# A change to a kernel

A Trainium2 kernel in Tile. Each change is traced through the code before it is run; then its result is given, and at the end why.

## The inputs

The reference program's inputs, by name, type and shape:

~~~text
L0_attn_x: float32 [2, 2048, 512]
L0_attn_Wq: float32 [512, 2048]
L0_attn_Wk: float32 [512, 2048]
L0_attn_Wv: float32 [512, 2048]
L0_attn_Wa: float32 [512, 16]
L0_attn_ba: float32 [16]
L0_attn_Wb: float32 [512, 16]
L0_attn_bb: float32 [16]
L0_attn_Wg: float32 [512, 2048]
L0_attn_Wo: float32 [2048, 512]
L0_attn_qcw: float32 [2048, 4]
L0_attn_qcb: float32 [2048]
L0_attn_kcw: float32 [2048, 4]
L0_attn_kcb: float32 [2048]
L0_attn_vcw: float32 [2048, 4]
L0_attn_vcb: float32 [2048]
L0_attn_ln_w: float32 [128]
L0_attn_ln_b: float32 [128]
L0_ffn_topk_idx: int32 [2, 256, 4]
L0_ffn_topk_weight: float32 [2, 256, 4]
L0_ffn_gate_weight: float32 [16, 352, 512]
L0_ffn_up_weight: float32 [16, 352, 512]
L0_ffn_down_weight: float32 [16, 512, 352]
~~~

## The kernel

This version passes the check below. Parts that the changes do not touch are left out, as marked.

~~~python
from contextlib import ExitStack
from functools import partial
import concourse.bass as bass
import concourse.tile as tile
from concourse import mybir
from concourse._compat import with_exitstack
F32 = mybir.dt.float32
I32 = mybir.dt.int32
AF = mybir.ActivationFunctionType
E = mybir.EngineType
ALU = mybir.AluOpType
PSUM = bass.MemoryType.PSUM
DRAM = bass.MemoryType.DRAM
P = 128
NB, T, HID = 2, 2048, 512
H, D, KS = 16, 128, 4
# ... lines 17 to 22 stand in the diff
HG = 2
NP = H // HG
NHC = HG * NC
Q = 32
NQ = C // Q
NE, FI, TOPK, NFT = 16, 352, 4, 512
FT = [(0, 128), (128, 128), (256, 96)]
FC = NFT // P
NT = NFT * TOPK // P + NE - 1
EPS = 1e-5
DW = C + 1
K_LE, K_LT, K_GT, K_ONE, K_COL = range(5)
N_CONST = 5
@with_exitstack
def block_kernel(ctx, tc, x, wq, wk, wv, wg, wo, wa, wb, ba, bb, par, consts,
                 topk_idx, topk_w, ew0, ew1, ew2, ewd0, ewd1, out):
# ... lines 39 to 50 stand in the diff
    prm = cp.tile([P, 3 * H * (KS + 1) + 2], F32)
    nc.sync.dma_start(out=prm, in_=par)
    def tap(p, h, j):
        o = (p * H + h) * KS + j
        return prm[:, o:o + 1]
    def cbias(p, h):
        o = 3 * H * KS + p * H + h
        return prm[:, o:o + 1]
# ... lines 59 to 62 left out
    second = cp.tile([P, 1], F32)
# ... lines 64 to 69 left out
    bt = {}
    tw = cp.tile([P, FC * TOPK], F32)
    pos = cp.tile([P, FC * TOPK], I32)
    wrow = cp.tile([P, NT], I32)
# ... lines 74 to 80 stand in the diff
              for p in range(NP)] for b in range(NB)]
    bt_d = dp.tile([P, NC, H], F32, name="bt_d")
    oT_d = [[dp.tile([P, H, C], F32, name=f"oT_d{b}_{c}") for c in range(NC)] for b in range(NB)]
    y_d = dp.tile([NT * P, HID], F32, name="y_d")
    xn_d = dp.tile([NFT, HID], F32, name="xn_d")
    k_d = [[dp.tile([HG, P, BLK], F32, name=f"k_d{u}_{k}") for k in range(NBK)]
           for u in range(NB * NP)]
    aT_d = [dp.tile([P, NHC, C], F32, name=f"aT_d{u}") for u in range(NB * NP)]
    X_d = [dp.tile([2, HG, NQ, NC, Q * Q], F32, name=f"X_d{u}") for u in range(NB * NP)]
# ... lines 90 to 112 stand in the diff
    def load_w(pool, tag, w, h0, name):
        t = pool.tile([P, NKT, HG * D], F32, tag=tag, name=name, bufs=1)
        nc.sync.dma_start(out=t, in_=w[:, h0 * D:(h0 + HG) * D].rearrange("(k p) f -> p k f", p=P))
        return t
    def proj_part(ps, w, h, xt, ks):
# ... lines 118 to 127 stand in the diff
    def load_wk(u):
        if u < NB * NP and u not in wks:
            wks[u] = load_w(ap, "wk", wk, u % NP * HG, f"wk{u}")
    rows = {}
    def ask(u, blk, h):
        if u < NB * NP:
            rows[u, blk, h] = row = ap.tile([P, CB * DW], F32, tag="row", name="row")
            nc.sync.dma_start(
                out=row, in_=a_d[u // NP][u % NP * HG + h, blk * CB * DW:(blk + 1) * CB * DW]
                .partition_broadcast(P))
    def dec_start(u, blk, h):
        dec = ap.tile([P, CB, DW], F32, tag="decA", name="decA", bufs=2)
        for c in range(CB):
            ci, hh = blk * CB + c, u % NP * HG + h
            nc.scalar.activation(dec[:, c, :], unit, AF.Identity, scale=bt[u // NP][:, ci, hh:hh + 1])
        return dec
    def dec_run(dec, u, blk, h):
        flat, n = dec.rearrange("p c j -> p (c j)"), CB * DW
        i = nc.vector.tensor_tensor_scan(flat, rows.pop((u, blk, h)), flat, 0.0, ALU.mult, ALU.add)
        nc.sync.dma_start(out=dec_d[u // NP][u % NP][blk][:, h * n:(h + 1) * n], in_=flat)
        m = blk * HG + h + 1
        ask(u + m // (NBK * HG), m // HG % NBK, m % HG)
        return i
    def scores(ps, kt):
        for c in range(CB):
            a = kt[:, c * C:(c + 1) * C]
            nc.tensor.matmul(ps[:, c * C:(c + 1) * C], lhsT=a, rhs=a, start=True, stop=True)
    def put_a(ps, dec, u, blk, h):
        aT = ap.tile([P, CB, C], F32, tag="aTf", name="aTf", bufs=2)
        nc.vector.scalar_tensor_tensor(
            aT, ps.rearrange("p (c j) -> p c j", c=CB), -1.0 / D, dec[:, :, 0:C], ALU.mult, ALU.mult)
        o = h * NC + blk * CB
        nc.sync.dma_start(out=aT_d[u][:, o:o + CB, :], in_=aT)
    def begin_keys(u):
        load_wk(u)
        if u == NP:
            bt[1] = beta_of()
            nc.sync.dma_start(out=bt[1], in_=bt_d)
    def inverses(u):
        Y = ap.tile([P, Q, Q], F32, tag="Y", name="Y")
# ... lines 168 to 174 left out
        for j in range(1, Q - 1):
# ... lines 176 to 178 left out
            col, row = Y[:, 0:j, j:j + 1], Y[:, j:j + 1, j + 1:]
# ... lines 180 to 187 left out
        X = ap.tile([P, Q, Q], F32, tag="X", name="X")
        nc.gpsimd.tensor_copy(X, Y.rearrange("p j i -> p i j"))
        for s, t in enumerate((X, Y)):
            nc.sync.dma_start(out=X_d[u][s].rearrange("h g c e -> (h g c) e"),
# ... lines 192 to 209 stand in the diff
    blocks = [(u, blk) for u in range(NB * NP) for blk in range(NBK)]
# ... lines 211 to 217 stand in the diff
        if u not in ws:
            ws[u] = [load_w(bp, tag, w, u % NP * HG, f"{tag}{u}") for tag, w in WS]
        decs = bp.tile([P, HG, CB, DW], F32, tag="decB", name="decB")
        nc.sync.dma_start(
            out=decs, in_=dec_d[b][u % NP][blk].rearrange("p (h c j) -> p h c j", h=HG, c=CB))
        kt = bp.tile([P, HG, BLK], F32, tag="k", name="k")
        nc.sync.dma_start(out=kt, in_=k_d[u][blk].rearrange("h p t -> p h t"))
        qt = bp.tile([P, HG, BLK], F32, tag="q", name="q")
        qg = bp.tile([P, HG, BLK], F32, tag="qg", name="qg")
        have[n] = (decs, kt, qt, qg, [None] * HG, [])
    def load_ops(n):
        u, blk = blocks[n]
        op = ops[n % 2]
        for h in range(HG):
            hc = slice(h * NC + blk * CB, h * NC + (blk + 1) * CB)
            cc = slice(blk * CB, (blk + 1) * CB)
            def put(k, row, a, q=Q):
                nc.sync.dma_start(out=op[k][row:row + q, :, row:row + q], in_=a)
            def block(form, g):
                return X_d[u][form, h, g, cc, :].rearrange("c (i j) -> i c j", j=Q)
            for pr in range(2):
                lo, hi, row = 2 * pr, 2 * pr + 1, 64 * h + Q * (1 - pr)
                put("a32", row, aT_d[u][lo * Q:hi * Q, hc, hi * Q:(hi + 1) * Q])
                put("ihi", row, block(1, hi))
                nc.sync.dma_start(out=op["ilo"][row:row + Q], in_=block(0, lo))
            for g in range(2):
                row = 64 * h + Q * g
                col = Q * (2 - g)
                nc.sync.dma_start(out=op["top"][row:row + Q, :, col:col + Q], in_=block(0, g))
                put("bot", 64 * h + Q * g, block(1, 2 + g))
            put("a64", 64 * h, aT_d[u][0:64, hc, 64:C], 64)
    def gate_tile(n):
        g = have[n][-1]
# ... lines 251 to 270 stand in the diff
            return
# ... lines 272 to 280 stand in the diff
        if p == 0:
            nc.scalar.activation(qt[:, h, :], cv, AF.Silu)
            yield
            nc.gpsimd.tensor_tensor(qg[:, h, :], qt[:, h, :], gin, ALU.mult)
        else:
            vs[h] = bp.tile([P, BLK], F32, tag="v", name="v", bufs=4)
            nc.scalar.activation(vs[h], cv, AF.Silu)
    def key_item(u, blk, h, xts, later=None):
        b = u // NP
# ... lines 290 to 303 stand in the diff
        yield
        conv_sum(raw, cv, 1, h0 + h)
        yield
        kt = ap.tile([P, BLK], F32, tag="kf", name="kf", bufs=2)
        nc.scalar.activation(kt, cv, AF.Silu)
# ... lines 309 to 321 stand in the diff
                pass
    opp = ctx.enter_context(tc.tile_pool(name="ops", bufs=1))
    ops += [{k: opp.tile([P, CB, n], F32, tag=f"{k}{i}", name=f"{k}_{i}")
             for k, n in (("a32", C), ("ilo", Q), ("ihi", C), ("top", 3 * Q), ("bot", C), ("a64", C))}
# ... lines 326 to 329 left out
    with ExitStack() as es:
        pre = es.enter_context(tc.tile_pool(name="pre", bufs=1))
        cstf = pre.tile([P, N_CONST * P + 1], F32, tag="cst", name="cst")
        wab = pre.tile([P, NKT, 2 * H], F32, tag="wab", name="wab")
        nc.sync.dma_start(out=wab[:, :, 0:H], in_=wa.rearrange("(k p) h -> p k h", p=P))
        nc.sync.dma_start(out=wab[:, :, H:], in_=wb.rearrange("(k p) h -> p k h", p=P))
        bab = pre.tile([P, 2 * H], F32, tag="bab", name="bab")
# ... lines 337 to 342 stand in the diff
        def fetch(b, g):
            for i, tag in enumerate(("q", "qg")):
                t = bp.tile([P, 2, HID], F32, tag=tag, name="xin")
                for c in range(g * CB + 2 * i, g * CB + 2 * i + 2):
                    xins[b, c] = t[:, c % 2, :]
                    nc.sync.dma_start(out=xins[b, c], in_=x[b, c * C:(c + 1) * C, :])
        def moments(b, g):
            mv = np_.tile([P, CB, 2], F32, tag="mv", name="mv")
# ... lines 351 to 356 left out
            rs = np_.tile([P, CB], F32, tag="rs", name="rs")
# ... lines 358 to 367 left out
        def turned(b, c):
            g, i = divmod(c, CB)
            if b > 0:
                if i % 2 == 0:
                    xts[b, c] = half("xt", [P, NKT, 2 * C])
                else:
                    xts[b, c] = xts[b, c - 1]
# ... lines 375 to 382 stand in the diff
            for k in range(NKT):
                nc.tensor.transpose(pt[:, k * P:(k + 1) * P], xn[:, k * P:(k + 1) * P], ident)
            nc.scalar.copy(to, pt.rearrange("p (k t) -> p k t", k=NKT))
        def gated(b, c):
            to = turns.pop((b, c))
            if c == 0:
                psgs[b] = bank(ps_o, "o")
# ... lines 390 to 399 stand in the diff
            nc.vector.tensor_tensor(
                z, psgs.pop(b).rearrange("p (c h) -> p c h", c=NC),
                bass.AP(bab.tensor, bab.offset, [bab.ap[0], (0, NC), bab.ap[1]]), ALU.add)
            nc.vector.scalar_tensor_tensor(az, z, -1.0, z, ALU.mult, ALU.max)
# ... lines 404 to 422 left out
            def rows_of(s):
                pt = bank(ps_c, "c")
# ... lines 425 to 439 left out
            for name, m in (("in", K_LE), ("ex", K_LT), ("sf", K_GT), ("to", K_ONE)):
                pc = bank(ps_c, "c")
# ... lines 442 to 457 left out
            yield
        fetch(0, 0)
        begin_keys(0)
        nc.sync.dma_start(out=cstf, in_=consts[:, DW:])
# ... lines 462 to 467 stand in the diff
                if i not in kgen:
                    kgen[i] = key_item(*keyed[i], get_xT, later if i >= 8 else None)
                next(kgen[i], None)
        def saves():
# ... lines 472 to 474 left out
        with tc.manual_schedule(engines={E.PE, E.DVE, E.Activation, E.Pool}):
            moments(0, 0)
            for g in range(NBK):
                for c in range(g * CB, (g + 1) * CB):
                    scaled(0, c)
                    turned(0, c)
                    if c > 0:
                        gated(0, c - 1)
                    if c % CB == 1 and g + 1 < NBK:
# ... lines 484 to 489 stand in the diff
                    key_step(g - 1), key_step(g - 1)
            gated(0, NC - 1)
            d0, d1 = decays(0), decays(1)
            fetch(1, 0), fetch(1, 1)
# ... lines 494 to 500 left out
            key_step(2)
            drain(d0)
            scaled(1, 0), scaled(1, 1)
# ... lines 504 to 510 stand in the diff
                old = t - 3
                if t == 11:
                    loads(0)
                    firsts = [item(0, what, h, later)
                              for what, h in (("q", 0), ("v", 0), ("q", 1), ("v", 1), ("g", 0), ("g", 1))]
                if t == 11:
                    inv = inverses(0)
                    next(inv)
                p = firsts[t - 11] if 0 <= t - 11 < 6 else iter(())
                p1 = firsts[t - 12] if 0 <= t - 12 < 6 else iter(())
                if first:
# ... lines 522 to 528 stand in the diff
                    turned(1, n1 + 1)
                else:
                    next(d1, None)
# ... lines 532 to 537 left out
                put_a(pk, dec, *keyed[old])
                key_step(t)
                next(p1, None), next(p1, None)
# ... lines 541 to 546 stand in the diff
                    if n1 < NC:
                        scaled(1, n1), scaled(1, n1 + 1)
                    if n1 % CB and nxt + 1 < NBK:
# ... lines 550 to 556 left out
            drain(d1, r, inv)
# ... lines 558 to 561 left out
        return t.rearrange("p (h j) -> p h j", h=HG)
    def wide(a):
        n = a.ap[1][1]
# ... lines 565 to 570 stand in the diff
        u, blk = blocks[n]
        b = u // NP
        hs = slice((u % NP) * HG, (u % NP) * HG + HG)
        decs, kt, qt, _, vs, _ = have[n]
        op = ops[n % 2]
        ci, cs = blk * CB + c, slice(c * C, (c + 1) * C)
        inv = invs[(n * CB + c) % len(invs)]
# ... lines 578 to 581 left out
        px = bank(ps_l, "l")
        nc.tensor.matmul(px[:, 0:Q], lhsT=op["a32"][:, c, :], rhs=op["ilo"][:, c, :],
                         start=True, stop=True)
        pk = bank(ps_l, "l")
# ... lines 586 to 589 left out
        xs = k2.tile([P, Q], F32, tag="xs", name="xs")
# ... lines 591 to 595 left out
        pz = bank(ps_l, "l")
# ... lines 597 to 607 left out
        kv = k2.tile([P, 2, HG, D], F32, tag="kv", name="kv")
# ... lines 609 to 614 left out
        nc.gpsimd.tensor_tensor(kg, kv[:, 0], bcast(gd1[b][:, ci, hs], D), ALU.mult)
        yield
        px = bank(ps_l, "l")
# ... lines 618 to 624 stand in the diff
        yield
        pz = bank(ps_l, "l")
        nc.tensor.matmul(pz[:, 0:C], lhsT=xs, rhs=bot, start=True, stop=True)
# ... lines 628 to 630 left out
    def after(n, c):
        u, blk = blocks[n]
        b = u // NP
        h0 = (u % NP) * HG
        _, kt, _, qg, _, _ = have[n]
        pT, kv, kg, inv = found.pop((n, c))
        ci, cs = blk * CB + c, slice(c * C, (c + 1) * C)
# ... lines 638 to 673 left out
        po = bank(ps_o, "o")
# ... lines 675 to 681 left out
        mv = k2.tile([P, HG, 2], F32, tag="mv", name="mv")
        for h in range(HG):
            st = k2.tile([P, 6], F32, tag="st", name="st")
            nc.vector.bn_stats(st, po[:, h * D:(h + 1) * D])
            nc.vector.bn_aggr(mv[:, h, :], st)
# ... lines 687 to 704 stand in the diff
            nc.tensor.transpose(pt[:, h * C:(h + 1) * C], o[:, h, :], ident)
        yield
        oT = k2.tile([P, HG, C], F32, tag="oT", name="oT")
# ... lines 708 to 710 left out
        nc.vector.scalar_tensor_tensor(
            oT, gate_tile(n)[:, :, cs], 1.0, oT, ALU.add, ALU.mult)
        nc.sync.dma_start(out=oT_d[b][ci][:, h0:h0 + HG, :], in_=oT)
    def recurrence(b, first):
# ... lines 715 to 739 stand in the diff
                            for _ in inv:
                                pass
# ... lines 742 to 858 stand in the diff
    idx = small("idx", n, I32)
    nc.sync.dma_start(out=idx.rearrange("p (c k) -> p c k", c=FC),
                      in_=topk_idx.rearrange("(c p) k -> p c k", p=P))
# ... lines 862 to 871 left out
    for e in range(NE):
        nc.vector.scalar_tensor_tensor(sel[:, e * n:(e + 1) * n], idf, float(e), ones, ALU.is_equal, ALU.mult)
    cum = small("cum", NE * n)
    nc.vector.tensor_tensor_scan(cum, goes, sel, 0.0, ALU.mult, ALU.add)
# ... lines 876 to 885 stand in the diff
    nc.vector.tensor_copy(cnt, pc[:, 0:NE * n].rearrange("p (e n) -> p e n", n=n)[:, :, n - 1])
    tiles = small("tiles", NE)
    nc.vector.memset(tiles, 0.0)
# ... lines 889 to 900 left out
    at = cum
# ... lines 902 to 919 left out
    first = small("first", NT + 1)
# ... lines 921 to 929 left out
    hot = small("hot", n * NT).rearrange("p (n i) -> p n i", n=n)
    nc.vector.tensor_tensor(hot, ge[:, :, 0:NT], ge[:, :, 1:], ALU.subtract)
    for c in range(FC):
# ... lines 933 to 939 stand in the diff
            place = mp.tile([P, P], F32, tag="place", name="place", bufs=8)
            nc.vector.tensor_scalar(place, cst[:, K_COL, :], nth[:, i:i + 1], None, ALU.is_equal)
            places.append(place)
# ... lines 943 to 947 left out
def experts(nc, bank, ps_p, half, mp, ident, wrow, trow, xn_d, y_d, ews, ewd):
# ... lines 949 to 953 left out
        return gather(mp.tile([P, HID], F32, tag="xg", name="xg", bufs=1), xn_d, trow, i)
# ... lines 955 to 960 left out
    xg, w = tokens(0), [gate_up(0, f) for f in range(len(FT))]
    yield
    for i in range(NT):
        pt = bank(ps_p, "p")
# ... lines 965 to 967 left out
        xt = mp.tile([P, NKT, P], F32, tag="xgT", name="xgT", bufs=1)
# ... lines 969 to 974 left out
        for f, (_, fn) in enumerate(FT):
# ... lines 976 to 992 left out
        for f, (_, fn) in enumerate(FT):
# ... lines 994 to 996 left out
        y = mp.tile([P, HID], F32, tag="xgT", name="y", bufs=1)
# ... lines 998 to 1005 left out
    row, col = i[:, None], i[None, :]
# ... lines 1007 to 1018 left out
    parts = {f"ew{i}": gu[..., f0:f0 + fn].reshape(NE * P, -1) for i, (f0, fn) in enumerate(FT)}
# ... lines 1020 to 1024 left out
def kernel(**inputs):
# ... lines 1026 to 1042 left out
    args = [nc.dram_tensor(k, v.shape, mybir.dt.from_np(v.dtype), kind="ExternalInput").ap()
            for k, v in arrays.items()]
    args.append(nc.dram_tensor("out", (NB, T, HID), F32, kind="ExternalOutput").ap())
# ... lines 1046 to 1049 left out
~~~

## The check

Each version is built for the chip and then run in the instruction-level simulator with its race detector on. The run must end, and the outputs must be finite and agree with the reference within bounds. A version can fail by a data race, a semaphore race, a deadlock, NaN or inf, wrong values, a read of memory that it has not written, or a refusal by the build. The simulator fills memory that was never written with NaN and refuses most reads of bytes that still belong to an earlier tile. Tile gives a tile its slot at its first write; tiles of one tag take their slots in the order in which the code first writes them, while other ready work may be reordered; a deadlock over slots is found when the kernel is built. The race detector takes semaphore waits and drains, with what follows from them, as order. Queue order serves between TensorE's matmuls and transposes, except in the row-tile case below; on another engine it does not order a compute instruction's write after an earlier compute instruction's read, whatever the distance. It also counts as data races, when nothing orders them, two engines on one PSUM bank and 32-partition quadrant, reads included; two matmuls from different row tiles of one tiling mode into one bank and quadrant; and two Pool instructions in which different Q7 cores both read or both write the same 16 partitions, the cores being counted from each operand's start partition. A wait on an engine's compute instruction covers its earlier compute instructions. Most reads of SBUF or PSUM bytes last written under another tensor's name are refused, padding included.

## Change 1, to the kernel above

~~~diff
--- before.py
+++ after.py
@@ -17,6 +17,7 @@
 C = 128
 NC = T // C
 BLK = 512
+TH = BLK // 2
 NBK = T // BLK
 CB = BLK // C
 NKT = HID // P
@@ -39,12 +40,18 @@
     nc = tc.nc
     cp = ctx.enter_context(tc.tile_pool(name="const", bufs=1))
     dp = ctx.enter_context(tc.tile_pool(name="spill", bufs=1, space=DRAM))
-    ps_p = ctx.enter_context(tc.tile_pool(name="ps_p", bufs=3, space=PSUM))
+    ps_p = ctx.enter_context(tc.tile_pool(name="ps_p", bufs=1, space=PSUM))
+    ps_y = ctx.enter_context(tc.tile_pool(name="ps_y", bufs=1, space=PSUM))
+    ps_z = ctx.enter_context(tc.tile_pool(name="ps_z", bufs=1, space=PSUM))
     ps_l = ctx.enter_context(tc.tile_pool(name="ps_l", bufs=2, space=PSUM))
     ps_c = ctx.enter_context(tc.tile_pool(name="ps_c", bufs=2, space=PSUM))
     ps_o = ctx.enter_context(tc.tile_pool(name="ps_o", bufs=1, space=PSUM))
     def bank(pool, tag):
         return pool.tile([P, 512], F32, tag=tag, name=tag)
+    turn = [0]
+    def any_bank():
+        turn[0] += 1
+        return bank(*((ps_p, "p"), (ps_y, "y"), (ps_z, "z"))[turn[0] % 3])
     unit = cp.tile([P, DW], F32)
     nc.sync.dma_start(out=unit, in_=consts[:, 0:DW])
     ident = unit[:, 1:DW]
@@ -74,7 +81,7 @@
     trow = cp.tile([P, NT], I32)
     halo = [[cp.tile([P, KS - 1], F32, tag=f"halo{p}{h}", name=f"halo{p}{h}") for h in range(HG)]
             for p in range(3)]
-    xT_d = dp.tile([NBK, P, NKT * BLK], F32, name="xT_d")
+    xs_d = [[dp.tile([P, 7, 2 * TH], F32, name=f"xs_d{b}_{k}") for k in range(NBK)] for b in range(NB)]
     a_d = [dp.tile([H, NC * DW], F32, name=f"a_d{b}") for b in range(NB)]
     gin_d = [dp.tile([H, T], F32, name=f"gin_d{b}") for b in range(NB)]
     dec_d = [[[dp.tile([P, CB * HG * DW], F32, name=f"dec_d{b}_{p}_{k}") for k in range(NBK)]
@@ -90,23 +97,31 @@
     xp = ctx.enter_context(tc.tile_pool(name="xT", bufs=1))
     ap = ctx.enter_context(tc.tile_pool(name="first", bufs=1))
     cvp = ctx.enter_context(tc.tile_pool(name="conv", bufs=3))
+    x0 = {}
     xT = {}
-    def conv_taps(ps, p, h0, h, blk, later=None):
+    def new_raw(p, h, blk):
         raw = cvp.tile([P, KS - 1 + BLK], F32, tag="raw", name="raw")
         if blk == 0:
             nc.gpsimd.memset(raw[:, 0:KS - 1], 0.0)
         else:
             nc.gpsimd.tensor_copy(raw[:, 0:KS - 1], halo[p][h])
+        return raw
+    def save_halo(raw, p, h, blk):
+        if blk < NBK - 1:
+            nc.gpsimd.tensor_copy(halo[p][h], raw[:, BLK:])
+    def last_tap(of, p, h0, h):
+        cv = cvp.tile([P, BLK], F32, tag="cv", name="cv")
+        nc.scalar.activation(cv, of, AF.Identity, bias=cbias(p, h0 + h), scale=tap(p, h0 + h, KS - 1))
+        return cv
+    def conv_taps(ps, p, h0, h, blk, later=None):
+        raw = new_raw(p, h, blk)
         nc.scalar.copy(raw[:, KS - 1:], ps)
-        if blk < NBK - 1:
-            save = partial(nc.gpsimd.tensor_copy, halo[p][h], raw[:, BLK:])
-            if later is None:
-                save()
-            else:
-                later.append(save)
-        cv = cvp.tile([P, BLK], F32, tag="cv", name="cv")
-        nc.scalar.activation(cv, ps, AF.Identity, bias=cbias(p, h0 + h), scale=tap(p, h0 + h, KS - 1))
-        return raw, cv
+        save = partial(save_halo, raw, p, h, blk)
+        if later is None:
+            save()
+        else:
+            later.append(save)
+        return raw, last_tap(ps, p, h0, h)
     def conv_sum(raw, cv, p, h):
         for j in range(KS - 2, -1, -1):
             nc.vector.scalar_tensor_tensor(cv, raw[:, j:j + BLK], tap(p, h, j), cv, ALU.mult, ALU.add)
@@ -118,10 +133,6 @@
         for k in ks:
             nc.tensor.matmul(ps, lhsT=w[:, k, h * D:(h + 1) * D], rhs=xt[k],
                              start=(k == 0), stop=(k == NKT - 1))
-    def proj(w, h, xt):
-        ps = bank(ps_p, "p")
-        proj_part(ps, w, h, xt, range(NKT))
-        return ps
     wks = {}
     def beta_of():
         return ap.tile([P, NC, H], F32, tag="bt", name="bt")
@@ -192,18 +203,7 @@
                               in_=t.rearrange("p i j -> p (i j)"))
         yield
     def get_xT(b, blk):
-        if (b, blk) not in xT:
-            xT[b, blk] = xp.tile([P, NKT, BLK], F32, tag="xT", name=f"xT{b}_{blk}", bufs=NBK)
-            nc.sync.dma_start(out=xT[b, blk], in_=xT_d[blk].rearrange("p (k t) -> p k t", k=NKT))
-        return [xT[b, blk][:, k, :] for k in range(NKT)]
-    def ahead(b, blk):
-        xa = []
-        for i in range(2):
-            t = half("xA", [P, 2, BLK])
-            nc.sync.dma_start(out=t, in_=xT_d[blk][:, i * 2 * BLK:(i + 1) * 2 * BLK]
-                              .rearrange("p (k t) -> p k t", k=2))
-            xa += [t[:, 0, :], t[:, 1, :]]
-        return xa
+        return [x0[blk][:, k, :] for k in range(NKT)]
     def half(name, shape):
         return xp.tile(shape, F32, tag="xA", name=name, bufs=3)
     bp = ctx.enter_context(tc.tile_pool(name="blk", bufs=2, reuse_waits="tile"))
@@ -211,7 +211,7 @@
     WS = (("wq", wq), ("wv", wv), ("wg", wg))
     ws, have, found, state, outs = {}, {}, {}, {}, {}
     ops = []
-    PLAN = (("q", 0), ("k", 0)), (("q", 1), ("v", 0)), (("g", 0), ("k", 1)), (("v", 1), ("g", 1))
+    PLAN = "qvkg"
     def loads(n):
         u, blk = blocks[n]
         b = u // NP
@@ -251,20 +251,21 @@
         if not g:
             g.append(bp.tile([P, HG, BLK], F32, tag="g", name="g"))
         return g[0]
+    def get_gin(b, head, blk):
+        gin = bp.tile([P, BLK], F32, tag="gin", name="gin", bufs=1)
+        nc.sync.dma_start(out=gin, in_=gin_d[b][head, blk * BLK:(blk + 1) * BLK].partition_broadcast(P))
+        return gin
     def item(n, what, h, later=None):
         u, blk = blocks[n]
         b = u // NP
         h0 = (u % NP) * HG
         _, _, qt, qg, vs, _ = have[n]
-        ps = bank(ps_p, "p")
+        ps = any_bank()
         i = "qvg".index(what)
         xt, w = get_xT(b, blk), ws[u][i]
         proj_part(ps, w, h, xt, range(2))
         yield
         proj_part(ps, w, h, xt, range(2, NKT))
-        if (blk, h) == (NBK - 1, HG - 1) and (u + 1) // NP == b:
-            tag, w = WS[i]
-            ws.setdefault(u + 1, [None] * 3)[i] = load_w(bp, tag, w, (u + 1) % NP * HG, f"{tag}{u + 1}")
         yield
         if what == "g":
             nc.scalar.activation(gate_tile(n)[:, h, :], ps, AF.Tanh, scale=0.5)
@@ -272,9 +273,7 @@
         p = 0 if what == "q" else 2
         raw, cv = conv_taps(ps, p, h0, h, blk, later)
         if p == 0:
-            gin = bp.tile([P, BLK], F32, tag="gin", name="gin", bufs=1)
-            nc.sync.dma_start(
-                out=gin, in_=gin_d[b][h0 + h, blk * BLK:(blk + 1) * BLK].partition_broadcast(P))
+            gin = get_gin(b, h0 + h, blk)
         yield
         conv_sum(raw, cv, p, h0 + h)
         yield
@@ -290,14 +289,14 @@
         h0 = u % NP * HG
         if (blk, h) == (0, 0):
             begin_keys(u)
-        ps = bank(ps_p, "p")
+        ps = any_bank()
         if h == 0:
             xas[u] = xts(b, blk)
         xt, w = xas[u], wks[u]
         proj_part(ps, w, h, xt, range(2))
         yield
         proj_part(ps, w, h, xt, range(2, NKT))
-        if (blk, h) == (NBK - 1, HG - 1) and u + 1 != NP + 2:
+        if (blk, h) == (NBK - 1, HG - 1):
             load_wk(u + 1)
         yield
         raw, cv = conv_taps(ps, 1, h0, h, blk, later)
@@ -309,13 +308,6 @@
         nc.sync.dma_start(out=k_d[u][blk][h], in_=kt)
         kts[u, blk, h] = kt
     kts, xas = {}, {}
-    def projection(n):
-        loads(n)
-        for what, h in (("q", 0), ("v", 0), ("q", 1), ("v", 1), ("g", 0), ("g", 1)):
-            for _ in item(n, what, h):
-                pass
-            yield
-        load_ops(n)
     def drain(*gens):
         for g in gens:
             for _ in g:
@@ -337,6 +329,7 @@
         nc.sync.dma_start(out=bab[:, 0:H], in_=ba.partition_broadcast(P))
         nc.sync.dma_start(out=bab[:, H:], in_=bb.partition_broadcast(P))
         cst = cstf[:, 0:N_CONST * P].rearrange("p (n j) -> p n j", j=P)
+        xp0 = es.enter_context(tc.tile_pool(name="x0", bufs=NBK))
         np_ = es.enter_context(tc.tile_pool(name="norm", bufs=2))
         mp = es.enter_context(tc.tile_pool(name="moe", bufs=2))
         xins, xns, xts, turns, psgs = {}, {}, {}, {}, {}
@@ -375,8 +368,8 @@
                 to = xts[b, c][:, :, c % 2 * C:(c % 2 + 1) * C]
             else:
                 if i == 0:
-                    xT[b, g] = xp.tile([P, NKT, BLK], F32, tag="xT", name=f"xT{b}_{g}", bufs=NBK)
-                to = xT[b, g][:, :, i * C:(i + 1) * C]
+                    x0[g] = xp0.tile([P, NKT, BLK], F32, tag="x0", name=f"x0_{g}")
+                to = x0[g][:, :, i * C:(i + 1) * C]
             turns[b, c] = to
             xn = xns.pop((b, c))
             pt = bank(ps_c, "c")
@@ -390,10 +383,23 @@
             for k in range(NKT):
                 nc.tensor.matmul(psgs[b][:, c * 2 * H:(c + 1) * 2 * H], lhsT=to[:, k, :],
                                  rhs=wab[:, k, :], start=(k == 0), stop=(k == NKT - 1))
-            if b > 0 and c % 2 == 1:
-                g, o = c // CB, (c - 1) % CB * C
-                nc.sync.dma_start(
-                    out=xT_d[g].rearrange("p (k t) -> p k t", k=NKT)[:, :, o:o + 2 * C], in_=xts[b, c])
+        def combine(b, g):
+            if b > 0:
+                first, second = xts[b, g * CB], xts[b, g * CB + 2]
+            else:
+                first, second = x0[g][:, :, 0:TH], x0[g][:, :, TH:]
+            b11, b21, b12, b22 = first[:, 0:2], first[:, 2:], second[:, 0:2], second[:, 2:]
+            eng = nc.vector if b > 0 else nc.gpsimd
+            def new():
+                return bp.tile([P, 2, TH], F32, tag="v", name="t", bufs=4)
+            t1, t2, t4 = new(), new(), new()
+            eng.tensor_tensor(t1, b12, b11, ALU.subtract)
+            eng.tensor_tensor(t2, b22, t1, ALU.subtract)
+            eng.tensor_tensor(t4, b21, t2, ALU.subtract)
+            t3 = b12 if b > 0 else new()
+            eng.tensor_tensor(t3, b22, b12, ALU.subtract)
+            for i, t in enumerate((b11, b21, t2, t1, t3, t4, b22)):
+                nc.sync.dma_start(out=xs_d[b][g][:, i, :].rearrange("p (k t) -> p k t", k=2), in_=t)
         def decays(b):
             four = [bp.tile([P, 2, 2 * NC * H], F32, tag="g", name=n) for n in ("zaz", "lgtwo")]
             z, az, lg, _ = (t[:, i, :].rearrange("p (c h) -> p c h", c=NC) for t in four for i in range(2))
@@ -462,6 +468,7 @@
         fetch(0, 1)
         later = []
         keyed = [(u, blk, h) for u in range(2) for blk in range(NBK) for h in range(HG)]
+        keyed += [(2, 0, h) for h in range(HG)]
         kgen, pend, decs0 = {}, {}, {}
         def key_step(i):
             if 0 <= i < len(keyed):
@@ -484,6 +491,7 @@
                         moments(0, g + 1)
                 if g + 2 < NBK:
                     fetch(0, g + 2)
+                combine(0, g)
                 if g > 1:
                     key_step(g - 2)
                 if 0 < g < 3:
@@ -504,7 +512,7 @@
             key_step(1), key_step(0)
             moments(1, 1)
             n1 = 0
-            r = route(nc, bank, ps_p, mp, cst, cstf[:, N_CONST * P:], topk_idx, topk_w, tw, pos, wrow, trow)
+            r = route(nc, any_bank, mp, cst, cstf[:, N_CONST * P:], topk_idx, topk_w, tw, pos, wrow, trow)
             inv, firsts = iter(()), []
             for t in range(3, len(keyed) + 3):
                 first = t < 11
@@ -522,7 +530,7 @@
                     turned(1, n1)
                 dec = dec_start(*keyed[old])
                 key_step(t - 2)
-                pk = bank(*((ps_l, "l") if old < 8 else (ps_p, "p")))
+                pk = bank(ps_l, "l") if old < 8 else any_bank()
                 scores(pk, kts.pop(keyed[old]))
                 if first:
                     gated(1, n1)
@@ -541,6 +549,8 @@
                 next(p, None)
                 if first:
                     n1 += 2
+                    if n1 % CB == 0:
+                        combine(1, n1 // CB - 1)
                     nxt = n1 // CB + 1
                     if n1 % CB and 1 < nxt < NBK:
                         moments(1, nxt)
@@ -565,6 +575,133 @@
         return bass.AP(a.tensor, a.offset, [a.ap[0], (0, C // n), a.ap[1]])
     HW = HG * D
     k2 = ctx.enter_context(tc.tile_pool(name="chunk", bufs=2, reuse_waits="tile"))
+    sums, parts, owed = {}, {}, []
+    def summed(tag, u, w):
+        s = k2.tile([P, 3, 2, D], F32, tag=f"s{tag}", name=f"s{tag}{u}", bufs=1)
+        sums[tag, u] = s
+        a11, a12, a21, a22 = w[:, 0:2, 0:D], w[:, 2:, 0:D], w[:, 0:2, D:], w[:, 2:, D:]
+        nc.gpsimd.tensor_tensor(s[:, 0], a21, a22, ALU.add)
+        yield
+        nc.gpsimd.tensor_tensor(s[:, 1], s[:, 0], a11, ALU.subtract)
+        yield
+        nc.gpsimd.tensor_tensor(s[:, 2], a12, s[:, 1], ALU.subtract)
+        yield
+        nc.gpsimd.tensor_tensor(a21, a11, a21, ALU.subtract)
+    PARTS = ((0, 2), (2, 4), (4, 5), (5, 7))
+    def x_part(j, b, blk, where=None):
+        lo, hi = PARTS[j]
+        t = half("xa", [P, 2, 2, TH]) if where is not None else k2.tile(
+            [P, 2, 2, TH], F32, tag="xr", name="xr", bufs=4)
+        (parts if where is None else where)[j] = t
+        nc.sync.dma_start(out=t[:, 0:hi - lo], in_=xs_d[b][blk][:, lo:hi, :].rearrange(
+            "p s (k t) -> p s k t", k=2))
+    def x_of(n):
+        return blocks[n][0] // NP, blocks[n][1]
+    def group(what, u, blk, xs, n=None, used=None):
+        b, h0 = u // NP, u % NP * HG
+        if what == "k":
+            if blk == 0:
+                begin_keys(u)
+            p, w, s = 1, wks[u], sums["wk", u]
+        else:
+            i = "qvg".index(what)
+            p, w, s = (0, 2, None)[i], ws[u][i], sums[WS[i][0], u]
+        a = (w[:, 0:2, 0:D], w[:, 2:, 0:D], s[:, 2], w[:, 2:, D:], s[:, 0], s[:, 1], w[:, 0:2, D:])
+        def product(ps, i, j, slot, start):
+            for k in range(2):
+                nc.tensor.matmul(ps[:, 0:TH], lhsT=a[i - 1][:, k, :], rhs=xs[j][:, slot, k, :],
+                                 start=start and k == 0, stop=k == 1, skip_group_check=not start)
+        def snap(i):
+            e = k2.tile([P, TH], F32, tag=f"e{i}", name=f"e{i}", bufs=1)
+            nc.scalar.copy(e, py[:, 0:TH])
+            return e
+        def raw_of(h):
+            if p is None:
+                return cvp.tile([P, KS - 1 + BLK], F32, tag="raw", name="raw")
+            return new_raw(p, h, blk)
+        lo, hi = slice(KS - 1, KS - 1 + TH), slice(KS - 1 + TH, KS - 1 + BLK)
+        py, pz = bank(ps_y, "y"), bank(ps_z, "z")
+        product(py, 1, 0, 0, True)
+        product(pz, 2, 0, 1, True)
+        if used:
+            used(0)
+        yield
+        e = snap(1)
+        r0 = raw_of(0)
+        nc.vector.tensor_tensor(r0[:, lo], pz[:, 0:TH], e, ALU.add)
+        yield
+        pz = bank(ps_z, "z")
+        product(py, 6, 1, 0, False)
+        product(pz, 5, 1, 1, True)
+        if used:
+            used(1)
+        yield
+        e2 = snap(2)
+        yield
+        product(py, 7, 2, 0, False)
+        if used:
+            used(2)
+        yield
+        e3 = snap(3)
+        r1 = raw_of(1)
+        nc.vector.tensor_tensor(r1[:, hi], pz[:, 0:TH], e3, ALU.add)
+        yield
+        product(py, 4, 3, 0, False)
+        product(pz, 3, 3, 1, False)
+        if used:
+            used(3)
+        if blk == NBK - 1:
+            if what == "k":
+                load_wk(u + 1)
+                if u + 1 < NB * NP:
+                    owed.append(summed("wk", u + 1, wks[u + 1]))
+            elif (u + 1) // NP == b:
+                tag, w = WS[i]
+                ws.setdefault(u + 1, [None] * 3)[i] = w = load_w(bp, tag, w, (u + 1) % NP * HG, f"{tag}{u + 1}")
+                owed.append(summed(tag, u + 1, w))
+        yield
+        if what == "g":
+            g = gate_tile(n)
+            nc.scalar.activation(g[:, 1, 0:TH], py[:, 0:TH], AF.Tanh, scale=0.5)
+            nc.vector.tensor_tensor(r0[:, hi], pz[:, 0:TH], e2, ALU.add)
+            yield
+            nc.scalar.activation(g[:, 0, :], r0[:, KS - 1:], AF.Tanh, scale=0.5)
+            nc.scalar.activation(g[:, 1, TH:], r1[:, hi], AF.Tanh, scale=0.5)
+            return
+        nc.scalar.copy(r1[:, lo], py[:, 0:TH])
+        nc.vector.tensor_tensor(r0[:, hi], pz[:, 0:TH], e2, ALU.add)
+        yield
+        for h, r in enumerate((r0, r1)):
+            cv = last_tap(r[:, KS - 1:], p, h0, h)
+            save_halo(r, p, h, blk)
+            if what == "q":
+                gin = get_gin(b, h0 + h, blk)
+            yield
+            conv_sum(r, cv, p, h0 + h)
+            yield
+            if what == "q":
+                _, _, qt, qg, _, _ = have[n]
+                nc.scalar.activation(qt[:, h, :], cv, AF.Silu)
+                nc.gpsimd.tensor_tensor(qg[:, h, :], qt[:, h, :], gin, ALU.mult)
+            elif what == "v":
+                vs = have[n][4]
+                vs[h] = bp.tile([P, BLK], F32, tag="v", name="v", bufs=4)
+                nc.scalar.activation(vs[h], cv, AF.Silu)
+            else:
+                kt = ap.tile([P, BLK], F32, tag="kf", name="kf", bufs=2)
+                nc.scalar.activation(kt, cv, AF.Silu)
+                nc.sync.dma_start(out=k_d[u][blk][h], in_=kt)
+                kts[u, blk, h] = kt
+            yield
+    def projection(n):
+        loads(n)
+        u, blk = blocks[n]
+        for what, (tag, _), w in zip("qvg", WS, ws[u]):
+            drain(summed(tag, u, w))
+            used = (lambda j: x_part(j, *x_of(n + 1))) if what == "g" else None
+            for _ in group(what, u, blk, parts, n, used):
+                yield
+        load_ops(n)
     ex = experts(nc, bank, ps_p, half, k2, ident, wrow, trow, xn_d, y_d, (ew0, ew1, ew2), (ewd0, ewd1))
     next(ex)
     def before(n, c):
@@ -618,7 +755,7 @@
         nc.tensor.matmul(px[:, 0:C], lhsT=op["a64"][:, c, :], rhs=wide(top[:, 0:64]), start=True, stop=True)
         yield
         xs = k2.tile([P, C], F32, tag="xs2", name="xs2")
-        nc.vector.tensor_copy(xs, px[:, 0:C])
+        nc.scalar.copy(xs, px[:, 0:C])
         for h in range(HG):
             r = slice(64 * h, 64 * h + 64)
             nc.scalar.copy(inv[64:C, h, 64:C], bot[r, r])
@@ -687,18 +824,21 @@
         rs = k2.tile([P, HG], F32, tag="rs", name="rs")
         nc.vector.tensor_scalar(rs, mv[:, :, 1], EPS, None, ALU.add)
         nc.gpsimd.tensor_tensor(rs, rs, mhalf[:, 0:HG], ALU.pow)
-        outs[n, c] = (po, mv, rs)
+        nb = k2.tile([P, HG], F32, tag="nb", name="nb")
+        for h in range(HG):
+            nc.gpsimd.tensor_scalar(nb[:, h:h + 1], mv[:, h, 0:1], rs[:, h:h + 1], -1.0, ALU.mult, ALU.mult)
+        outs[n, c] = (po, nb, rs)
     def output(n, c):
         u, blk = blocks[n]
         b = u // NP
         h0, ci, cs = (u % NP) * HG, blk * CB + c, slice(c * C, (c + 1) * C)
-        po, mv, rs = outs.pop((n, c))
+        po, nb, rs = outs.pop((n, c))
         for _ in range(3):
             yield
         o = k2.tile([P, HG, D], F32, tag="o", name="o")
         for h in range(HG):
-            nc.vector.tensor_scalar(o[:, h, :], po[:, h * D:(h + 1) * D], mv[:, h, 0:1],
-                                    rs[:, h:h + 1], ALU.subtract, ALU.mult)
+            nc.scalar.activation(o[:, h, :], po[:, h * D:(h + 1) * D], AF.Identity,
+                                 bias=nb[:, h:h + 1], scale=rs[:, h:h + 1])
         yield
         pt = bank(ps_c, "c")
         for h in range(HG):
@@ -715,25 +855,33 @@
         for _ in first:
             pass
         n0 = b * NP * NBK
-        steps = [(n, c) for n in range(n0, n0 + NP * NBK) for c in range(CB)]
+        n1 = n0 + NP * NBK
+        steps = [(n, c) for n in range(n0, n1) for c in range(CB)]
         none = iter(())
-        slots = []
         wos = None
+        ahead = {}
         def step(g):
             next(g, None)
-        inv = last = hold = none
-        mine = {}
+        inv = last = tail = older = none
+        pending = []
         with tc.manual_schedule(engines={E.PE, E.DVE, E.Activation, E.Pool}):
+            if b == 0:
+                for j in range(len(PARTS)):
+                    x_part(j, *x_of(n0 + 1))
+                drain(summed("wq", 0, ws[0][0]))
+                owed.extend(((summed("wv", 0, ws[0][1])), summed("wk", 2, wks[2]), summed("wg", 0, ws[0][2])))
+            due = [(0, g) for g in owed]
+            owed.clear()
             for m, at in enumerate([*steps, None, None]):
                 z = after(*steps[m - 1]) if 0 < m <= len(steps) else none
                 y = output(*steps[m - 2]) if m > 1 else none
-                a, pair, key = none, [none, none], None
+                a, grp, key, sm = none, none, None, none
+                c = m % CB
                 if at:
                     n, c = at
                     u, blk = blocks[n]
-                    ci = blk * CB + c
                     if c == 0:
-                        if n + 1 < n0 + NP * NBK:
+                        if n + 1 < n1:
                             loads(n + 1)
                             load_ops(n + 1)
                         if blk == 0:
@@ -742,117 +890,142 @@
                             inv = inverses(u + 1) if u + 1 < NB * NP else none
                             step(inv)
                     a = before(n, c)
-                    for i, (what, h) in enumerate(PLAN[c]):
-                        if what == "k":
-                            if u + 2 < NB * NP:
-                                key = (u + 2, blk, h)
-                                pair[i] = key_item(*key, get_xT if (u + 2) // NP == b else ahead)
-                        elif n + 1 < n0 + NP * NBK:
-                            pair[i] = item(n + 1, what, h)
-                A, B = pair
-                ps = None
+                    what = PLAN[c]
+                    ku, kb = (u + 2, blk + 1) if blk < NBK - 1 else (u + 3, 0)
+                    if c == 1 and ku < NB * NP and ku // NP != b and n + 1 < n1:
+                        ahead.clear()
+                        for j in range(3):
+                            x_part(j, ku // NP, kb, ahead)
+                    if what == "k":
+                        if ku < NB * NP:
+                            if (ku // NP, kb) == x_of(n + 1):
+                                grp = group("k", ku, kb, parts)
+                            else:
+                                grp = group("k", ku, kb, ahead,
+                                            used=lambda j: j == 0 and x_part(3, ku // NP, kb, ahead))
+                            pending += [(ku, kb, h) for h in range(HG)]
+                    elif n + 1 < n1:
+                        more = what == "g" and n + 2 < NB * NP * NBK and (n + 2 < n1 or b == 0)
+                        grp = group(what, *blocks[n + 1], parts, n + 1,
+                                    (lambda j: x_part(j, *x_of(n + 2))) if more else None)
+                if due and due[0][0] <= m:
+                    sm = due.pop(0)[1]
                 if m >= len(steps) - NC and b == NB - 1:
                     ci = m - len(steps) + NC
                     if ci == 1:
-                        wos = load_wo(b)
+                        wos = load_wo((xp, "xA", 2, 3), (xp, "xA", 2, 3), (xp, "xA", 2, 3), (ap, "wk", 2, 1), (ap, "Y", 2, 1),
+                                      (ap, "X", 2, 1), (ap, "kf", 1, 2), (ap, "kf", 1, 2), (ap, "decA", 1, 2), (ap, "decA", 1, 2))
                     if ci == 3:
-                        slots.append(pieces())
-                    if ci == 4:
-                        slots.append([(big(), H)])
+                        slot = Slot((ap, "row", 4, 1), (k2, "xg", 4, 1), (k2, "xgT", 4, 1), (k2, "swk", 4, 1))
+                        slot.ask(b, 0)
                     for _ in last:
                         pass
-                    last = none
-                    if ci > 3:
-                        last = out_chunk(b, ci - 4, wos, *got)
-                    if ci >= 3:
-                        got = get_out(b, ci - 3, slots[(ci - 3) % 2])
-                step(z), step(a), step(hold), step(last)
-                step(A), step(z), step(a), step(hold)
-                if at and ci > 0:
+                    last = out_chunk(b, ci - 4, wos, slot, ci - 3) if ci > 3 else none
+                if c < HG and pending and m > 0:
+                    key = pending.pop(0)
+                step(tail), step(older), step(z), step(a), step(last), step(tail)
+                step(grp), step(a), step(z), step(tail), step(y), step(y), step(y), step(y), step(sm)
+                if key:
+                    dec = dec_start(*key)
+                if at and c > 0:
                     step(inv)
-                step(z), step(a), step(ex), step(last)
-                step(A), step(z), step(a), step(y), step(y), step(y), step(y), step(hold), step(ex)
-                step(z), step(a), step(y), step(A), step(last)
-                if at and ci > 0:
+                step(z), step(a), step(grp), step(ex), step(last)
+                step(grp), step(z), step(tail), step(a), step(ex), step(sm)
+                if key:
+                    dec_run(dec, *key)
+                step(a), step(z), step(y), step(grp), step(last)
+                if key:
+                    ps = bank(ps_p, "p")
+                    scores(ps, kts.pop(key))
+                if at and c > 0:
                     step(inv)
-                step(B), step(a), step(z), step(y), step(A)
-                step(a), step(ex), step(last), step(y)
-                done = mine.pop("kt", None)
-                if done:
-                    ps = bank(ps_p, "p")
-                    scores(ps, kts.pop(done[0]))
+                step(grp), step(a), step(z), step(tail), step(y), step(sm)
                 if key:
-                    mine["dec"] = dec_start(*key)
-                step(B), step(a), step(A), step(y)
-                if done:
-                    put_a(ps, done[1], *done[0])
-                if key:
-                    dec = mine.pop("dec")
-                    dec_run(dec, *key)
-                    mine["kt"] = (key, dec)
-                step(ex)
-                if at and ci > 0:
+                    put_a(ps, dec, *key)
+                step(a), step(grp), step(ex), step(last), step(y)
+                step(grp), step(a), step(y), step(tail), step(ex), step(sm)
+                if at and c > 0:
                     step(inv)
-                for g in (a, z, y, hold, A):
+                for g in (a, z, y):
                     for _ in g:
                         pass
-                hold = B
-        for g in (hold, last):
+                for _ in older:
+                    pass
+                older, tail = tail, grp
+                for _ in sm:
+                    pass
+                due += [(m + 2, g) for g in owed]
+                owed.clear()
+        for g in (older, tail, last):
             for _ in g:
                 pass
-        if slots:
+        drain(*(g for _, g in due))
+        if wos:
             for c in range(NC - 2, NC):
-                if c > NC - 2:
-                    got = get_out(b, c, slots[c % 2])
-                drain(out_chunk(b, c, wos, *got))
-    def big():
-        return xp.tile([P, H, C], F32, tag="xT", name="oTf", bufs=NBK)
-    def load_wo(b):
+                drain(out_chunk(b, c, wos, slot, c + 1))
+    def load_wo(*places):
         wos = []
-        for pool, tag, n, bufs in ((xp, "xA", 2, 3), (xp, "xA", 2, 3), (ap, "wk", 2, 1), (ap, "Y", 2, 1), (ap, "X", 2, 1),
-                                   (ap, "kf", 1, 2), (ap, "kf", 1, 2), (xp, "xT", 4, NBK)):
-            t = pool.tile([P, n, HID], F32, tag=tag, name=f"wo{b}_{len(wos)}", bufs=bufs)
+        for pool, tag, n, bufs in places:
+            t = pool.tile([P, n, HID], F32, tag=tag, name=f"wo{len(wos)}", bufs=bufs)
             o = len(wos) * D
             nc.sync.dma_start(out=t, in_=wo[o:o + n * D, :].rearrange("(h p) o -> p h o", p=P))
             wos += [t[:, h, :] for h in range(n)]
         return wos
-    def pieces():
-        return [(half("oTa", [P, 8, C]), 8),
-                *((ap.tile([P, 4, C], F32, tag="decA", name="oTa", bufs=2), 4) for _ in range(2))]
-    def get_out(b, c, parts):
-        heads = []
-        for t, n in parts:
-            o = len(heads)
+    class Slot:
+        def __init__(self, *places):
+            self.places, self.tiles = places, [None] * len(places)
+        def part(self, i, b, c):
+            pool, tag, n, bufs = self.places[i]
+            o = sum(p[2] for p in self.places[:i])
+            self.tiles[i] = t = pool.tile([P, n, C], F32, tag=tag, name="oTp", bufs=bufs)
             nc.sync.dma_start(out=t, in_=oT_d[b][c][:, o:o + n, :])
-            heads += [t[:, h, :] for h in range(n)]
-        xin = ap.tile([P, HID], F32, tag="aTf", name="xf", bufs=2)
-        nc.sync.dma_start(out=xin, in_=x[b, c * C:(c + 1) * C, :])
-        return heads, xin
-    def out_chunk(b, c, wos, heads, xin):
+        def ask(self, b, c):
+            for i in range(len(self.places)):
+                self.part(i, b, c)
+            self.get_x(b, c)
+        def get_x(self, b, c):
+            self.xin = ap.tile([P, HID], F32, tag="aTf", name="xf", bufs=2)
+            nc.sync.dma_start(out=self.xin, in_=x[b, c * C:(c + 1) * C, :])
+    def out_chunk(b, c, wos, slot, then=NC, pool=None):
+        xin = slot.xin
+        if then < NC:
+            slot.get_x(b, then)
         if b == 0 and c < FC:
             for j in range(c * TOPK, (c + 1) * TOPK):
                 yk = bp.tile([P, HID], F32, tag="v", name="yk", bufs=4)
                 nc.gpsimd.indirect_dma_start(
                     yk, None, y_d, bass.IndirectOffsetOnAxis(ap=pos[:, j:j + 1], axis=0))
                 nc.vector.scalar_tensor_tensor(xin, yk, tw[:, j:j + 1], xin, ALU.mult, ALU.add)
-        py = bank(ps_p, "p")
-        for h in range(H):
-            nc.tensor.matmul(py, lhsT=heads[h], rhs=wos[h], start=(h == 0), stop=(h == H - 1))
-            if h % 4 == 3:
-                if h == H - 1:
+        py = bank(*(pool or (ps_p, "p")))
+        h = 0
+        for i, t in enumerate(list(slot.tiles)):
+            n = slot.places[i][2]
+            for k in range(n):
+                nc.tensor.matmul(py, lhsT=t[:, k, :], rhs=wos[h], start=(h == 0), stop=(h == H - 1))
+                h += 1
+                if k == n - 1 and then < NC:
+                    slot.part(i, b, then)
+                if h == H:
                     nc.vector.tensor_tensor(xin, py, xin, ALU.add)
                     nc.sync.dma_start(out=out[b, c * C:(c + 1) * C, :], in_=xin)
-                yield
+                if h % 4 == 0:
+                    yield
     recurrence(0, ())
-    slots = [[(big(), H)] for _ in range(NBK - 1)]
-    wos, first = load_wo(0), projection(NP * NBK)
+    slots = [Slot((bp, "k", 8, 2), (bp, "g", 8, 2)),
+             Slot((bp, "decB", 8, 2), (ap, "decA", 4, 2), (ap, "decA", 4, 2)),
+             Slot((k2, "kv", 4, 2), (k2, "kv", 4, 2), (k2, "xg", 4, 1), (k2, "xgT", 4, 1))]
+    wos = load_wo((xp, "xA", 2, 3), (xp, "xA", 2, 3), (xp, "xA", 2, 3), (ap, "Y", 2, 1), (ap, "X", 2, 1),
+                  (ap, "kf", 1, 2), (ap, "kf", 1, 2), (bp, "q", 2, 2), (bp, "qg", 2, 2))
+    first = projection(NP * NBK)
+    for s in range(3):
+        slots[s].ask(0, s)
     for c in range(NC):
-        drain(out_chunk(0, c, wos, *get_out(0, c, slots[c % 3 if c < 12 else 1 + c % 2])))
-        if c > 12:
-            next(first, None)
-            next(first, None)
+        drain(out_chunk(0, c, wos, slots[c % 3], c + 3, (ps_l, "l")))
+        if c > 9:
+            for _ in range(8):
+                next(first, None)
     recurrence(1, first)
-def route(nc, bank, ps, mp, cst, number, topk_idx, topk_w, tw, pos, wrow, trow):
+def route(nc, any_bank, mp, cst, number, topk_idx, topk_w, tw, pos, wrow, trow):
     n = FC * TOPK
     def small(tag, cols, dt=F32):
         return mp.tile([P, cols], dt, tag=tag, name=tag, bufs=1)
@@ -876,10 +1049,10 @@
     run = goes
     nc.vector.tensor_tensor(run, cum, sel, ALU.subtract)
     yield
-    pr = bank(ps, "p")
+    pr = any_bank()
     nc.tensor.matmul(pr[:, 0:NE * n], lhsT=cst[:, K_LT, :], rhs=sel, start=True, stop=False)
     nc.tensor.matmul(pr[:, 0:NE * n], lhsT=cst[:, K_ONE, :], rhs=run, start=False, stop=True)
-    pc = bank(ps, "p")
+    pc = any_bank()
     nc.tensor.matmul(pc[:, 0:NE * n], lhsT=cst[:, K_ONE, :], rhs=cum, start=True, stop=True)
     yield
     cnt = small("cnt", NE)
@@ -933,7 +1106,7 @@
         h = hot[:, c * TOPK:(c + 1) * TOPK, :]
         nc.vector.tensor_scalar(h, h, tokf[:, c:c + 1], None, ALU.mult)
     yield
-    pt = bank(ps, "p")
+    pt = any_bank()
     for i0 in range(0, n, 8):
         places = []
         for i in range(i0, i0 + 8):
~~~

### Trace

1. The diff in order.
- New constant `TH`=256. PSUM pools become `ps_p`1, `ps_y`1, `ps_z`1, `ps_l`2, `ps_c`2, `ps_o`1; `any_bank` rotates p, y, z.
- `xT_d` is replaced by `xs_d` [P,7,512]. The conv helpers are split. `x0` tiles move to a pool inside `es`.
- `get_gin`, `item`, `key_item`, `keyed` (18 entries) and `combine` are new or changed.
- `summed`, `x_part` and `group` are new, with k2 tags `swq/swv/swg/swk`, `xr`, `e1..e3`; `projection` is changed.
- `xs2` is copied by ScalarE. `nb` is computed on GpSimd, and output normalization moves to ScalarE.
- The recurrence schedule, `load_wo`, `Slot`, `out_chunk` and `route` change.

2. PSUM count: 1+1+1+2+2+1 = 8 banks, each tile [P,512] F32 = 2 KiB. All eight fit exactly.

3. SBUF growth. In k2: four sums tiles at 768×4 = 3072 B (12288), `xr` 4×4096 = 16384, and e1..e3 at 3×1024 = 3072. That is 31744 B plus `nb`. The `xT` tag, 4×8192 = 32768 B, leaves the lasting pool. `x0` takes the same 32768 inside `es`, which closes. The lasting sum does not grow; the full total cannot be formed.

4. Is the seven-product algebra right? `combine` gives t1=b12−b11, t2=b22−t1, t4=b21−t2, t3=b22−b12. `summed` gives s0=a21+a22, s1=s0−a11, s2=a12−s1, and a21 becomes a11−a21. The stored order is b11,b21,t2,t1,t3,t4,b22, with parts (0,2),(2,4),(4,5),(5,7).
 - py = a11·b11 and pz = a12·b21; their sum goes to `r0[:, lo]`, head 0 first half.
 - py += s1·t2 gives U2, pz = s0·t1, then py += (a11−a21)·t3 gives U3. pz+U3 goes to `r1[:, hi]`.
 - py += a22·t4, where t4 carries the minus sign, gives head 1 first half. pz += s2·b22, and adding U2 gives head 0 second half.
 All four quarters match.

5. Accumulation flags. py opens with `start and k == 0` once, then continues without start. pz is a fresh tile for product 5 with start, then product 3 adds. The Trainium skill's PSUM page says a matmul without `first_mm` adds where the bit is set and overwrites where it is clear. py and pz are in different banks and each group covers columns 0:256, so neither clears the other. `snap` reads py between matmuls, and that page allows a synchronised read in mid-group.

6. In-place `t3 = b12` for b=1: is raw b12 wanted later? It is not among the seven stored items. t1 has read it already, and `gated(1, ...)` matmuls stand earlier in the code, so the write is ordered after them. For b=0 a fourth `v` tile is used, because `get_xT` still reads x0. Four slots suffice.

7. In-place a21: who still needs the raw weight? Unit 0's `item`s and `key_item` (2,0,h) use it in the preamble, before `drain(summed("wq", 0, ...))`. Afterwards only `group` reads it. Due list: m=0 runs wv, m=1 wk, m=2 wg; the plan needs q at 0 (drained), v at 1, k at 2, g at 3. Later units: a q load at m gives sums at m+2, needed at m+4; k at m+2 gives m+4, needed at m+6. Each is ready.

8. Steps of `group` in one m: `step(grp)` occurs seven times, reaching products 4 and 3. The remaining reads of py and pz are the tail's first step, and the next m begins with `step(tail)` before any `step(grp)`. So the single y and z slots are released before the next group writes. The tail takes six steps (segments 8 to 13) and segment 14 runs as `older`. `raw` has 3 slots: r0, r1, r0'; r1' needs r0, whose `conv_sum` is the tail's third step, before the sixth `step(grp)`. It closes.

9. Keys: group k at c=2, h=0's `kts` at c=3, h=1's at the next c=0; `pending` pops at c=0 and c=1. The last one of b=0, (10,0), has group at m=126 and pops at m=128 and 129, which the two None trips supply. `c = m % CB` gives 0 and 1 there.

10. `parts` replacement: g's `used(j)` loads after product j, and `xr` has four slots, so each load waits only for a product already issued. The lambda's `n` is read within the same m. At n=31, x_of(32)=(1,0) equals (10//8, 0), and `more` was true at n=30 because b==0, so the data is the right block. The half-filled part (4,5) is read at slot 0 only.

11. `ahead` takes three `xA` tiles at c=1 from n=23 (m=93), and the fourth after product 0 of the k group. Could experts' tiles hold `xA`? `experts` receives `half`, but its loads are left out, as is its step count. The old code also drew `xA` there, from m=96 and with two tiles. This stays open.

12. `ps_p` with one slot: `ps` lives from `scores` to `put_a`, with no `step(ex)` or `step(last)` between. Whether `experts` keeps a p bank across a yield lies in left-out lines, as does how long `route` keeps a rotating bank.

13. `Slot`: heads 8+8, 8+4+4, 4×4, and 4×4, all 16. The wos lists sum to 6+2+2+1+1+2+2 = 16 and 6+2+2+2+1+1+1+1 = 16. Three `xf` tiles are asked on a tag with two slots: x2 waits for chunk 0's `out` DMA, issued later on sync. Does that lock? SP is not in a manual schedule, so the `out` DMA can go before the waiting load, and chunk 0 needs only x0. Next, `k` order c9, c12, kt(32), c15: c15 needs c12's slot, asked for after its matmul. `g`: gate(32) comes after chunk 14 and takes c12's slot. `q`: wo takes one, qt(32) the other.

14. End of b=1: wos at m=113, when keys, `inverses` (drained at m=112) and loads of `wk` are finished. Chunk 0's output drains at m=114 and `slot.ask(b, 0)` is at m=115. Chunk ci−3 is always drained one m earlier.

15. Output: nb = mean·rs·(−1) on GpSimd from SBUF, and ScalarE computes po·rs+nb; that is the same value. ScalarE may read PSUM. y's read of po comes after only two z steps, where before it came after four, so po is freed no later relative to z.

16. Weighing: algebra, slot orders and data hand-overs hold in the printed lines. The riskiest access is the reuse of py/pz by the next group, closed by `step(tail)` heading each trip. The residual doubt is a slot deadlock through left-out lines of `experts` or `route`. The forecast is a pass.

Verdict before the run: it passes the check (chance of passing: 70 in 100).

### Result

The version produced NaN or inf.

~~~text
NonfiniteError: X_d1_298 has 4096 nan elements, 100%
~~~

## Trying a fix

The message says that 4096 elements of `X_d1` were all NaN. One `block(form, g)` view has CB·Q·Q = 4·1024 = 4096, so a `load_ops` read of unit 1's inverses met unwritten memory. `load_ops(4)` stands at the head of trip m=12. `inverses(1)` is created at m=0 and gets one `step(inv)` there. Before the change three more followed on each trip with `ci > 0`, `ci` being `blk * CB + c`: 1 + 11·3 = 34 by m=12. The change writes `c > 0`, which also skips m=4 and m=8: 1 + 9·3 = 28. The loop over j alone has 30 rounds, likely one yield each, and the `X_d` writes stand after it, so the read was traced first. Steps 7 to 9 and 14 never count these steps. A repair must restore 34 steps. All three guards have the slip, and later units repeat it; each unit takes NC trips from m=0, so `m % NC` is the old `ci`.

~~~diff
--- before.py
+++ after.py
@@ -928,5 +928,5 @@
                 if key:
                     dec = dec_start(*key)
-                if at and c > 0:
+                if at and m % NC > 0:
                     step(inv)
                 step(z), step(a), step(grp), step(ex), step(last)
@@ -938,5 +938,5 @@
                     ps = bank(ps_p, "p")
                     scores(ps, kts.pop(key))
-                if at and c > 0:
+                if at and m % NC > 0:
                     step(inv)
                 step(grp), step(a), step(z), step(tail), step(y), step(sm)
@@ -945,5 +945,5 @@
                 step(a), step(grp), step(ex), step(last), step(y)
                 step(grp), step(a), step(y), step(tail), step(ex), step(sm)
-                if at and c > 0:
+                if at and m % NC > 0:
                     step(inv)
                 for g in (a, z, y):
~~~

The 34 steps before each `load_ops` of a new unit are those of the passing kernel, so the `X_d` writes again precede the reads in code order and Tile can order them. No tile or byte is added. `aT_d[u + 1]` is complete before `inverses(u + 1)` starts. The run stopped early in the first recurrence, so a wrong value or race in the later groups, `Slot` or the left-out `experts` may still be hidden. A pass is likelier than not. Chance of passing: 77 in 100.

The patched version passed the check.

The pass confirms that the extra resumptions restore the hand-over, and the check found no second fault; the patched version was not run on a chip. The patch cures the fault and gives up nothing of the change. One yield per round remains a guess. "A repair must restore 34 steps" is too strong: draining `inv` before `load_ops` would serve too. "Each `load_ops` of a new unit" fails for unit 8, read by `projection` after 46 steps.

## Why change 1 failed

The rule is Tile's: it orders a read and a write by the order in which they are traced, so a read traced before its write gets no wait that could supply the data. Before the change, only the number of `step(inv)` calls protected these reads, because the draining `for _ in inv:` comes four trips after the reader. A chip would be harmed, loading whatever HBM held as inverse blocks (not run).

The trace in hindsight. Step 1 folded the changed guard into "The recurrence schedule", and no later step visited `if at and c > 0`. Step 14 is the only one to touch the generator: "`inverses` (drained at m=112)". It used the drain to show that buffers were free and never asked when `X_d` is first read. The unit drained there is read by `load_ops(n + 1)` four trips earlier, at m=108.

Step 16 then claimed that "data hand-overs hold in the printed lines", though this hand-over through DRAM had not been examined.

The printed diff removes `ci = blk * CB + c` and replaces `ci > 0` by `c > 0`. Counting resumptions up to the first reader, beside the trips of the printed loop, was enough for strong suspicion, though not proof without the yields. The doubts left open in steps 11 and 12 are not what failed; the patched version leaves those lines as they are.

To carry over. When a change rewrites the condition under which a generator is stepped, count its resumptions up to the first read of what it writes, not up to the loop that drains it, and compare them with the count in the passing code.
